# A change to a kernel

A Trainium2 kernel in raw Bass. Each change is traced through the code before it is run; then its result is given, and at the end why.

## The inputs

The reference program's inputs, by name, type and shape:

~~~text
x: float32 [4, 512, 512]
fside_BxS2xS2_0: float32 [4, 512, 512]
ctx_1024: float32 [4, 512, 256]
L0_attn_in_proj_weight: float32 [2048, 512]
L0_attn_conv1d_weight: float32 [1024, 1, 4]
L0_attn_x_proj_weight: float32 [160, 1024]
L0_attn_dt_proj_weight: float32 [1024, 128]
L0_attn_dt_proj_bias: float32 [1024]
L0_attn_A_log: float32 [1024, 16]
L0_attn_D: float32 [1024]
L0_attn_out_proj_weight: float32 [512, 1024]
L0_ffn_gate_w: float32 [16, 512]
L0_ffn_w1: float32 [16, 128, 512]
L0_ffn_w2: float32 [16, 512, 128]
L0_ffn_w3: float32 [16, 128, 512]
L0_ffn_ws_gate: float32 [512, 512]
L0_ffn_ws_up: float32 [512, 512]
L0_ffn_ws_down: float32 [512, 512]
L0_ffn_shared_gate_w: float32 [1, 512]
~~~

## The kernel

This version passes the check below. Parts that the changes do not touch are left out, as marked.

~~~python
from contextlib import ExitStack
import numpy as np
import concourse.bass as bass
from concourse import mybir
F32 = mybir.dt.float32
BF16 = mybir.dt.bfloat16
U32 = mybir.dt.uint32
ALU = mybir.AluOpType
ACT = mybir.ActivationFunctionType
AX = mybir.AxisListType
P = 128
B = 4
T = 512
D = 512
DI = 1024
NS = 16
DTR = 128
TAPS = 4
INT = 256
NE = 16
NSH = 4
TT = T // P
KD = D // P
NBLK = DI // P
UNITS = NBLK * NS
PAIRS = UNITS // 2
# ... lines 27 to 29 left out
W_RING = 4
TH = T // 2
SHARED = 2 * NSH
ROUTED = 2 * T // P + NE - 1
# ... lines 34 to 39 stand in the diff
MAGIC = 1.5 * 2.0 ** 23
W_SEQ = []
for _b in range(B + 1):
# ... lines 43 to 50 left out
W_POS = {key: n for n, key in enumerate(W_SEQ)}
# ... lines 52 to 64 left out
TAIL = 8
# ... lines 66 to 76 left out
GATHER_AT = PAIRS + TAIL - 2
COMBINE_AT = UNITS + TAIL - 2
# ... lines 79 to 91 left out
LINKS = {"A": 1 + 2 * NBLK, "LN": 8}
def build(nc, x, w_in, conv_w, xp_w, dt_w, dt_b, a_log, d_skip, out_w, gu_w, gu_wT, dn_w, dn_wT, gate_w,
          exp_w, out):
    with ExitStack() as ctx:
        def sb(name, shape, dt=F32):
            return ctx.enter_context(nc.sbuf_tensor(name, shape, dt))
        def sem(name):
            return ctx.enter_context(nc.semaphore(name))
        bc_dram = nc.dram_tensor("bc_dram", (2 * NS, T), F32, kind="Internal").ap()
        xs_dram = nc.dram_tensor("xs_dram", (ROUTED * P, D), F32, kind="Internal").ap()
        ys_dram = nc.dram_tensor("ys_dram", (ROUTED * P, D), F32, kind="Internal").ap()
# ... lines 103 to 118 left out
        ew_up = sb("ew_up", [P, UP_RING, 2 * D])
        ew_dn = sb("ew_dn", [P, DOWN_RING, D])
        x2 = sb("x2", [P, TT, D])
        x3T = sb("x3T", [P, KD, T])
        delta = sb("delta", [P, NBLK, T])
        u = sb("u", [P, NBLK, T])
        zg = sb("zg", [P, NBLK, T])
        BB = sb("BB", [P, NS, T])
        CB = sb("CB", [P, NS, T])
        du = sb("du", [P, 2, T])
        work = sb("work", [P, 6144])
        pairs = sb("pairs", [P, 4, T])
        etm = sb("etm", [P, 2, T + TAPS - 1])
        xn = sb("xn", [P, TT, D])
        xT = sb("xT", [P, KD, T])
        hm = sb("hm", [P, 2, T])
        st = sb("st", [P, TT, 6])
        mv = sb("mv", [P, TT, 2])
# ... lines 137 to 141 left out
        posi = sb("posi", [P, 2, TT], U32)
        tw = sb("tw", [P, 2, TT])
# ... lines 144 to 151 left out
        guw = CB[:, 0:4, :]
# ... lines 153 to 156 left out
        x1n = BB[:, 8:12, :]
        dnw = CB[:, 8:10, :].rearrange("p a (b i) -> p (a b) i", b=2)
# ... lines 159 to 165 left out
        eT = etf[:, T:2 * T].rearrange("p (s t) -> p s t", s=2)
        xs = hm
        xsT = [x3T[:, i, :].rearrange("p (k t) -> p k t", k=KD) for i in range(2)]
# ... lines 169 to 174 stand in the diff
        topi = rt[:, 224:256].bitcast(U32).rearrange("p (t e) -> p t e", t=TT)
        gm = rt[:, 256:280].rearrange("p (i t) -> p i t", i=6)
        first_tile = rt[:, 288:288 + NE + 1]
        behind = hm[0:1, 1, 0:ROUTED * NE].rearrange("p (s e) -> p s e", s=ROUTED)
# ... lines 179 to 181 left out
        bank = [ctx.enter_context(nc.psum_tensor(f"bank{i}", [P, 512], F32)) for i in range(8)]
        acc = bank[0:4]
        accb = [t[:, :].bitcast(BF16) for t in acc]
        down_ps = [bank[0], bank[3]]
# ... lines 186 to 197 left out
        def rows_bank(r):
            return bank[1] if r < 2 else bank[0]
        def width(v):
            return TH if v < SHARED else P
        R = bank[4:7]
        Y = bank[7]
        S = {n: sem(n) for n in (
# ... lines 205 to 209 left out
            "du_ready dbu_ready da_ready scan_done prod_done pair_ready pool_prod nsum_done y_done "
            "rows_ps rows_ready gu_done eth_ready t1_done t2_done down_done shared_done y_ready "
            "mix_done out_done zeros xs_zeroed scattered ys_back route_ready rank_ps route_done "
            "gate_sums gate_ready weights_ready skip_ready row_shifted "
# ... lines 214 to 219 stand in the diff
        down_in = [sem(f"down_in{i}") for i in range(DOWN_RING)]
# ... lines 221 to 226 stand in the diff
        class Chain:
            def __init__(self, eng, name, base):
                self.eng, self.sem, self.base, self.n = eng, S[name], base, 0
            def mark(self, ins):
                self.n += 1
                ins.then_inc(self.sem, 1)
            def wait(self):
                self.eng.wait_ge(self.sem, self.base + self.n)
            def __call__(self, ins):
                self.mark(ins)
                self.wait()
        def ring_uses(batches, i):
            return batches * ROUTED // 2 if (batches * ROUTED) % 2 == 0 else (batches * ROUTED + 1 - i) // 2
        block = ctx.enter_context(nc.Block())
        @block.sync
        def _(sp):
# ... lines 243 to 282 left out
            def expert(be, w):
                if w < SHARED:
                    return exp_w[NE + w % NSH]
                sp.wait_ge(S["route_done"], 2 * (be + 1))
                e = sp.value_load(te[0:1, w - SHARED:w - SHARED + 1], min_val=0, max_val=NE - 1)
                return exp_w[bass.DynSlice(e, 1), :, :].rearrange("o p d -> (o p) d")
# ... lines 289 to 316 left out
            def load_first_experts(be):
                for w in range(UP_RING):
                    load_up(be, w)
                for w in range(DOWN_RING):
                    load_down(be, w)
            def load_experts(be):
                for w in range(SHARED):
                    if w + UP_RING < SHARED:
                        load_up(be, w + UP_RING)
                    if w + DOWN_RING < SHARED:
                        load_down(be, w + DOWN_RING)
                sp.wait_ge(S["scattered"], 16 * 2 * TT * (be + 1))
                sp.wait_ge(S["weights_ready"], 2 * (be + 1))
                sp.wait_ge(S["dl_ps"], NBLK * min(be + 2, B))
                for j in range(ROUTED + 6):
                    if j == 3 and be + 2 < B:
                        load_x(be + 2)
                    if 0 <= j - 3 < ROUTED:
                        load_down(be, SHARED + j - 3)
                    if j < ROUTED:
                        load_rows(be, j)
                    if 0 <= j - 6 < ROUTED:
# ... lines 339 to 344 stand in the diff
                             (dtw, dt_w), (gatew, gate_w)):
                sp.dma_start(dst[:], src).then_inc(S["const_in"], 16)
            for b in range(B):
# ... lines 348 to 353 left out
                wait(sp, "q_ready", 4 * TT * (b - 1) + 2 * TT)
# ... lines 355 to 365 left out
                else:
                    load_x(1)
                    sp.wait_ge(S["zeros"], 1)
                    for r in range(ROUTED):
                        sp.dma_start(xs_dram[r * P:(r + 1) * P, :], x3T[:, 0, :]).then_inc(S["xs_zeroed"], 16)
                weights("o", b, 4, NBLK - 1)
                load_gate_up(b)
                if b + 1 < B:
                    weights("xi", b + 1, 0, 1)
                weights("o", b, NBLK - 1, NBLK)
                load_res(b)
# ... lines 377 to 385 stand in the diff
            nc.gpsimd.memset(ones[:], 1.0)
# ... lines 387 to 407 left out
            def norm(l):
                power("var_ready", l + 1, rstd[:], mv[:, :, 1], halfpow[:, 1, :], "rstd_ready")
                nc.gpsimd.tensor_tensor(row_shift[:], mv[:, :, 0], halfpow[:, 2, :], ALU.mult).then_inc(S["rstd_ready"], 1)
                pool.wait_ge(S["rstd_ready"], 2 * (l + 1))
                nc.gpsimd.tensor_tensor(row_shift[:], row_shift[:], rstd[:], ALU.mult).then_inc(S["row_shifted"], 1)
            def smooth(m, layer):
                kt = (KD, 2)[layer]
                power("s_arg", 2 * m + layer + 1, col[:, 4, 0:kt], col[:, 3, 0:kt], halfpow[:, 0, 0:kt], "s_pow")
# ... lines 416 to 428 left out
            def du_block(b, j):
                pool.wait_ge(S["delta_ready"], NBLK * b + j + 1)
                pool.wait_ge(S["u_ready"], NBLK * b + j + 1)
                wait(pool, "dbu_ready", PAIRS * b + NS // 2 * (j - 1))
                nc.gpsimd.tensor_tensor(du[:, j % 2, :], delta[:, j, :], u[:, j, :], ALU.mult
                                        ).then_inc(S["du_ready"], 1)
            def chunk(b, k):
# ... lines 436 to 438 left out
                wait(pool, "scan_done", UNITS * b + 2 * (k - CHUNK_SLOTS + 1))
                if k == 2:
                    pool.wait_ge(S["sum_ready"], NBLK * (b + 1))
# ... lines 442 to 447 stand in the diff
                    smooth(m, 0)
                    smooth(m, 1)
                if a is not None:
                    for i in range(4):
                        softplus_sum(a, i)
                    for i in range(4):
                        softplus_lost(a, i)
                    softplus_less(a, 0)
                    du_block(a, 0)
                    chunk(a, 0)
                    for i in range(1, 4):
                        softplus_less(a, i)
                if m is not None:
                    norm(2 * m + 1)
                if a is not None:
                    for i in range(4, 8):
                        softplus_sum(a, i)
            def scan_stage(b, scan, experts):
# ... lines 466 to 486 left out
                def scatter(i, t):
# ... lines 488 to 496 left out
                    nc.gpsimd.indirect_dma_start(xs_dram[:, :], bass.IndirectOffsetOnAxis(ap=posi[:, i, t:t + 1], axis=0),
                                                 xn[:, t, :], None).then_inc(S["scattered"], 16)
                def gather(i, t):
                    be = b - 1
                    if i == 0 and t == 0:
                        for s in range(2):
                            pool.wait_ge(ys_out[s], 16 * ring_uses(be + 1, s))
                        pool.wait_ge(S["gu_done"], VISITS * (be + 1))
                        pool.wait_ge(S["down_done"], VISITS * (be + 1))
                        pool.wait_ge(S["rows_ps"], ROUTED * (be + 1))
# ... lines 507 to 512 stand in the diff
                            du_block(b, k // (NS // 2) + 1)
# ... lines 514 to 520 left out
                    if experts:
# ... lines 522 to 524 left out
                            gate_weights()
                        for i in range(2):
# ... lines 527 to 541 stand in the diff
            def head(a, t):
                sc.wait_ge(S["a_tr_done"], TT * a + t + 1)
                if a > 0 and t == 0:
                    sc.wait_ge(S["nsum_done"], PAIRS * (a - 1) + NS // 2 * (NBLK - 2))
                nc.scalar.copy(xT[:, :, t * P:(t + 1) * P],
                               bank[0][:, :].rearrange("p (k t) -> p k t", k=KD)).then_inc(S["xT_ready"], 1)
# ... lines 548 to 594 left out
            def inverses(a, ms):
                for m in ms:
                    sc.wait_ge(S["sp_ln_ready"], NBLK * a + m + 1)
                    sc.wait_ge(S["sp_lost"], NBLK * a + m + 1)
                    nc.scalar.activation(sp_w[m % 4], sp_ln[m % 4], ACT.Exp, scale=-1.0
                                         ).then_inc(S["sp_inv_ready"], 1)
            def store(be):
                sc.wait_ge(S["mix_done"], 2 * TT * (be + 1))
# ... lines 603 to 608 stand in the diff
                    sc.wait_ge(S["delta_ready"], NBLK * b + j + 1)
                if c == 0:
                    sc.wait_ge(S["z_ready"], NBLK * (b + 1))
                    sc.wait_ge(S["relu_ready"], NBLK * (b + 1))
                if on_pool(q - RING):
                    wait(sc, "scan_done", q - RING + 1)
                else:
                    wait(sc, "prod_done", dve_products(q - RING + 1))
                nc.scalar.activation(R[q % RING][:, :], delta[:, j, :], ACT.Exp, scale=A_sb[:, j, n:n + 1]
                                     ).then_inc(S["da_ready"], 1)
            def scan_stage(b, scan, experts):
# ... lines 620 to 629 left out
                def router():
                    sc.wait_ge(S["ex_arg"], b)
                    nc.scalar.activation(pr[:, 0, :, :], pr[:, 0, :, :], ACT.Exp)
                    nc.scalar.activation(gm[:, 3, :], lg[:, :, NE], ACT.Exp, scale=-1.0).then_inc(S["ex_ready"], 1)
                def skip(j):
                    if j >= 2:
                        sc.wait_ge(S["nsum_done"], PAIRS * b + NS // 2 * (j - 1))
                    if j == NBLK - 2:
                        wait(sc, "rows_ps", ROUTED * b)
                        sc.wait_ge(S["bc_out"], 16 * (b + 1))
                    nc.scalar.activation(skip_diag(j), ident[:], ACT.Identity, scale=dsk[:, j:j + 1]
                                         ).then_inc(S["skip_ready"], 1)
# ... lines 642 to 647 stand in the diff
                    q, n = VISITS * (b - 1) + v, width(v)
                    sc.wait_ge(S["gu_done"], q + 1)
                    wait(sc, "t1_done", q - 1)
                    nc.scalar.activation(th[:, v % 2, 0:n], gu_bank(v)[:, 0:n], ACT.Tanh, scale=0.5
                                         ).then_inc(S["eth_ready"], 1)
# ... lines 653 to 663 stand in the diff
                        decay(b, p + 2)
                    if scan and p % NS == SKIP_AT and p // NS < NBLK:
# ... lines 666 to 683 left out
            def magic_rows(m, layer, side):
                src = ((x1n, guw), (act, dnw))[layer][side]
# ... lines 686 to 690 left out
            def row_norm(m, l):
                src, dst = ((xn, x1n), (x2, xn))[l % 2]
                sc.wait_ge(S["row_shifted"], l + 1)
                for t in range(TT):
                    nc.scalar.activation(dst[:, t, :], src[:, t, :], ACT.Identity, scale=rstd[:, t:t + 1],
                                         bias=row_shift[:, t:t + 1]).then_inc(S["xn_ready"], 1)
# ... lines 697 to 702 stand in the diff
                    nc.scalar.activation(hth[:, t, :], x1n[:, t, 0:INT], ACT.Silu).then_inc(S["hth_ready"], 1)
            def first():
# ... lines 705 to 734 left out
            def between(a, m):
# ... lines 736 to 782 left out
                row_norm(m, 2 * m + 1)
# ... lines 784 to 794 stand in the diff
                row_norm(m, 2 * m + 1)
            first()
            scan_stage(0, True, False)
            for b in range(1, B):
                between(b, b - 1)
# ... lines 800 to 806 stand in the diff
            def carrier():
                V.memset(rr[:, 0, 0:1], 0.0)
            def norm_stats(l, src, st, mv, var_ready, link):
# ... lines 810 to 815 stand in the diff
                link.wait()
                V.tensor_scalar(mv[:, :, 1], mv[:, :, 1], EPS_LN, None, ALU.add).then_inc(S[var_ready], 1)
                assert link.n == LINKS["LN"], ("LN", link.n)
# ... lines 819 to 827 left out
            def conv(a, m):
                link, xp = linkA[a], etm[:, m % 2, :]
# ... lines 830 to 832 left out
                for j in range(TAPS - 1):
                    ins = V.scalar_tensor_tensor(out=u[:, m, :], in0=xp[:, j:j + T], scalar=cw[:, m, j:j + 1],
# ... lines 835 to 853 left out
            def scan_stage(b, scan, experts):
# ... lines 855 to 889 left out
                def finish_shared(half):
                    ve.wait_ge(S["down_done"], VISITS * (b - 1) + NSH * (half + 1))
                    for i in range(TT // 2):
# ... lines 893 to 898 stand in the diff
                    if scan and p == 1:
                        for i in range(4, 8):
                            softplus(b, i)
                    if scan and 1 <= p <= UNITS and not on_pool(p - 1):
# ... lines 903 to 908 stand in the diff
                        if p == ROUTE_AT:
# ... lines 910 to 920 left out
                                expert_up(v)
# ... lines 922 to 930 stand in the diff
                        if p == NORM_AT:
                            head_shift(b + 1)
            def combine(be, i):
                if i == 0:
                    ve.wait_ge(S["ys_back"], 16 * 2 * TT * (be + 1))
                    ve.wait_ge(S["weights_ready"], 2 * (be + 1))
                for t in range(TT):
                    if i == 0:
                        ve.wait_ge(S["shared_done"], TT * be + t + 1)
                    else:
                        ve.wait_ge(S["mix_done"], 2 * TT * be + t + 1)
                    V.scalar_tensor_tensor(out=back[1 - i][t], in0=back[1 - i][t], scalar=tw[:, i, t:t + 1],
                                           in1=x2[:, t, :] if i == 0 else back[1][t],
                                           op0=ALU.mult, op1=ALU.add).then_inc(S["mix_done"], 1)
            linkX = Chain(ve, "linkX", 0)
            class Quant:
# ... lines 947 to 952 left out
                def reduce(self):
                    kt, link = self.kt, linkX
# ... lines 955 to 965 left out
                def smooth(self):
                    kt, link = self.kt, linkX
                    ve.wait_ge(S["s_pow"], self.r + 1)
                    link(V.tensor_scalar(col[:, 5, 0:kt], col[:, 4, 0:kt], EPS_Q, None, ALU.max))
                    link(V.reciprocal(col[:, 6, 0:kt], col[:, 5, 0:kt]))
# ... lines 971 to 975 left out
                def scale(self, side):
                    link = linkX
                    src, row = ((self.x, acc[1]), (self.w, acc[0]))[side]
                    r0 = TT * side
                    ve.wait_ge(S["sbc_ps"], 2 * self.r + side + 1)
                    if side == 1 and self.layer == 0:
                        ve.wait_ge(S["gu_in"], 16 * (self.b + 1))
                    for t in range(TT):
                        link.mark(V.tensor_tensor(src[:, t, :], src[:, t, :], row[:, 0:self.width], ALU.mult))
                    link.wait()
                def maxima(self, side):
# ... lines 987 to 992 stand in the diff
                    link(V.tensor_scalar(rr[:, 1, r0:r0 + TT], rr[:, 0, r0:r0 + TT], EPS_Q, 1.0 / QMAX,
                                         ALU.max, ALU.mult))
# ... lines 995 to 999 left out
                def integers(self, side):
                    for t in range(TT):
                        ve.wait_ge(S["mg_ready"], 2 * TT * self.r + TT * side + t + 1)
                        src, o = (self.x, self.w)[side][:, t, :], t * self.width
                        V.tensor_scalar(q_rows[side][:, o:o + self.width], src, MAGIC, QMAX,
                                        ALU.subtract, ALU.min).then_inc(S["q_ready"], 1)
                def transposed(self, side):
                    ve.wait_ge(S["qT_ps"], 2 * self.r + side + 1)
                    for k in range(0, self.kt, 2):
                        ins = V.tensor_scalar(q_cols[side][:, k * T:(k + 2) * T], accb[2 * side + k // 2][:, :],
                                              -QMAX, None, ALU.max)
                    ins.then_inc(S["qT_ready"], 1)
                def scaled(self, t, dst, ready):
                    if t == 0:
                        ve.wait_ge(S["wsc_ready"], self.r + 1)
                    ve.wait_ge(S["lin_ps"], TT * self.r + t + 1)
                    V.scalar_tensor_tensor(out=dst, in0=acc[t][:, :], scalar=rr[:, 1, t:t + 1], in1=wsc,
                                           op0=ALU.mult, op1=ALU.mult).then_inc(S[ready], 1)
            def residual(b):
                ve.wait_ge(S["o_used"], NBLK * (b + 1))
                ve.wait_ge(S["x_res"], 16 * (b + 1))
                ve.wait_ge(S["a_tr_done"], TT * min(b + 2, B))
                for t in range(TT):
                    V.tensor_tensor(xn[:, t, :], x1n[:, t, :], acc[t][:, :], ALU.add).then_inc(S["linkO"], 1)
            def column_scales(m, layer):
                wT, row, inv, kt, ready = ((guwT, 1, 2, KD, "guT_in"), (dnwT, 8, 7, 2, "dn_in"))[layer]
                link = linkX
                ve.wait_ge(S[ready], (16, 32)[layer] * (m + 1))
                for k in range(kt):
                    link.mark(V.tensor_reduce(col[:, row, k:k + 1], wT[:, k, :], AX.X, ALU.max,
                                              apply_absolute_value=True))
                link.wait()
                link(V.tensor_scalar(col[:, row, 0:kt], col[:, row, 0:kt], EPS_Q, None, ALU.max))
                link(V.reciprocal(col[:, inv, 0:kt], col[:, row, 0:kt]))
# ... lines 1034 to 1037 left out
            def second_residual(m, q):
                link_o = 3 * TT * m
                for t in range(TT):
                    q.scaled(t, acc[t][:, :], "linkO")
                for t in range(TT):
                    ve.wait_ge(S["linkO"], link_o + TT + t + 1)
                    V.tensor_tensor(x2[:, t, :], acc[t][:, :], xn[:, t, :], ALU.add).then_inc(S["linkO"], 1)
                ve.wait_ge(S["linkO"], link_o + 3 * TT)
            def row_stats(m, l):
                norm_stats(l, x2 if l % 2 else xn, st, mv, "var_ready", Chain(ve, "linkLN", LINKS["LN"] * l))
# ... lines 1048 to 1059 left out
            def between(a, m):
# ... lines 1061 to 1113 left out
                for i in range(4, 8):
# ... lines 1115 to 1124 stand in the diff
                q0.smooth()
                q0.diag(0)
# ... lines 1127 to 1133 stand in the diff
                q0.integers(1)
                q0.transposed(0)
                q0.transposed(1)
                for t in range(TT):
                    q0.scaled(t, x1n[:, t, :], "h_ready")
                gated_rows(m)
                q1.reduce()
                q1.smooth()
                q1.diag(0)
# ... lines 1143 to 1157 stand in the diff
                ve.wait_ge(S["lg_ps"], b + 1)
                linkG(V.tensor_reduce(gm[:, 0, :], lg[:, :, 0:NE], AX.X, ALU.max))
                V.tensor_tensor(pr[:, 0, :, :], lg[:, :, 0:NE], rows(gm[:, 0, :]), ALU.subtract
# ... lines 1161 to 1223 left out
        def _(pe):
# ... lines 1225 to 1283 left out
            def scan_stage(b, scan, experts):
# ... lines 1285 to 1304 left out
                def logits():
                    pe.wait_ge(S["x3_ready"], KD * b)
                    for t in range(TT):
                        for f in range(KD):
                            ins = mm(bank[0][:, t * (NE + 1):(t + 1) * (NE + 1)], x3T[:, f, t * P:(t + 1) * P],
                                     gatew[:, f, :], start=(f == 0), stop=(f == KD - 1))
                    ins.then_inc(S["lg_ps"], 1)
                def rank():
                    pe.wait_ge(S["route_ready"], 2 * b)
                    for i in range(2):
# ... lines 1315 to 1318 left out
                        for t in range(1, TT):
                            ins = mm(bank[3][:, (t + 1) * NE:5 * NE], ones[:], chosen[:, 0:(TT - t) * NE],
                                     start=False, stop=(i == 1 and t == TT - 1))
# ... lines 1322 to 1328 stand in the diff
                        pe.wait_ge(S["rows_ready"], n)
# ... lines 1330 to 1357 stand in the diff
                            pe.wait_ge(S["route_done"], 2 * b)
# ... lines 1359 to 1365 stand in the diff
                        if v == SHARED:
# ... lines 1367 to 1373 stand in the diff
                for p in range(UNITS + TAIL):
# ... lines 1375 to 1422 left out
            def linear(m, layer):
                r, kt = 2 * m + layer, (KD, 2)[layer]
                pe.wait_ge(S["qT_ready"], 2 * r + 2)
                for t in range(TT):
                    for f in range(kt):
                        ins = mm(acc[t][:, :], q_cols[0][:, f * T + t * P:f * T + (t + 1) * P],
                                 q_cols[1][:, f * T:(f + 1) * T], start=(f == 0), stop=(f == kt - 1))
                    ins.then_inc(S["lin_ps"], 1)
            def gated_rows(m):
                for t in range(TT):
                    pe.wait_ge(S["a_ready"], TT * m + t + 1)
                    for f in range(INT // P):
                        ins = nc.tensor.transpose(acc[f][:, t * P:(t + 1) * P], act[:, t, f * P:(f + 1) * P], ident[:])
                ins.then_inc(S["xc_ps"], 1)
            def mixer_part(m, k, t):
                if k == 0:
                    if t == 0 and m + 1 < B:
                        pe.wait_ge(S["xT_ready"], TT * (m + 2))
                    elif t == 0:
                        pe.wait_ge(S["rows_ready"], ROUTED * m)
                    elif t == 1 and m > 0:
                        pe.wait_ge(S["t2_done"], VISITS * m - 1)
                    elif t == 2:
                        wait(pe, "t2_done", VISITS * m)
                    elif t == 3:
                        wait(pe, "y_ready", ROUTED * m)
                pe.wait_ge(S["y_done"], NBLK * m + k + 1)
                weights_in("o", m, k)
                ins = mm(acc[t][:, :], zg[:, k, t * P:(t + 1) * P], wst[:, W_POS["o", m, k] % W_RING, :],
# ... lines 1452 to 1457 stand in the diff
            def first():
# ... lines 1459 to 1530 left out
            def last(m):
                mixer_out(m, NBLK - 1)
                norm_transposes(2 * m, x1n, acc, "xn_ready", "tr_done")
                diag_rows(m, 0, 0)
                diag_rows(m, 0, 1)
                scale_rows(m, 0)
                integers(m, 0, 0)
                integers(m, 0, 1)
                linear(m, 0)
                gated_rows(m)
                diag_rows(m, 1, 0)
                diag_rows(m, 1, 1)
                scale_rows(m, 1)
                integers(m, 1, 0)
                integers(m, 1, 1)
                linear(m, 1)
# ... lines 1547 to 1598 left out
~~~

## The check

Each version is built for the chip and then run in the instruction-level simulator with its race detector on. The run must end, and the outputs must be finite and agree with the reference within bounds. A version can fail by a data race, a semaphore race, a deadlock, NaN or inf, wrong values, a read of memory that it has not written, or a refusal by the build. The simulator fills memory that was never written with NaN and refuses most reads of bytes that still belong to an earlier tile.

## Change 1, to the kernel above

~~~diff
--- before.py
+++ after.py
@@ -34,6 +34,9 @@
 VISITS = SHARED + ROUTED
 UP_RING = 2
 DOWN_RING = 3
+LATE_RING = 14
+LATE_ROWS = 4
+LATE_AHEAD = 8
 EPS_LN = 1e-5
 EPS_Q = 1e-6
 QMAX = 127.0
@@ -169,6 +172,14 @@
         ys = [x3T[:, 2 + i, :] for i in range(2)]
         back = [[ew_up.rearrange("p s d -> p (s d)")[:, t * D:(t + 1) * D] for t in range(TT)],
                 [ew_dn[:, t, :] for t in range(TT - 1)] + [hm[:, 0, :]]]
+        BBf, CBf = (t.rearrange("p n t -> p (n t)") for t in (BB, CB))
+        late_w = ([BBf[:, i * 3 * D:(i + 1) * 3 * D] for i in range(5)] + [CBf[:, i * 3 * D:(i + 1) * 3 * D] for i in range(5)]
+                  + [work[:, i * 3 * D:(i + 1) * 3 * D] for i in range(4)])
+        late_shared = [t.rearrange("p m t -> p (m t)")[:, i * 3 * D:(i + 1) * 3 * D] for t in (delta, u) for i in range(2)]
+        late_xs = [zg[:, i, :] for i in range(LATE_ROWS)]
+        late_ys = [zg[:, LATE_ROWS + i, :] for i in range(LATE_ROWS)]
+        late_xsT = [pairs[:, i, :].rearrange("p (k t) -> p k t", k=KD) for i in range(LATE_ROWS)]
+        wrow = CB[:, 15, :]
         rt = hm[:, 0, :]
         pr = rt[:, 0:192].rearrange("p (i t e) -> p i t e", i=3, t=TT)
         top = rt[:, 192:224].rearrange("p (t e) -> p t e", t=TT)
@@ -214,6 +225,7 @@
             "x_res o_used guT_in gu_in dn_in var_ready rstd_ready xn_ready tr_done xc_ps s_arg s_pow diag_ready sbc_ps "
             "rinv_ready wdiag_ready mg_ready wsc_ps wsc_ready q_ready qT_ps qT_ready lin_ps h_ready hth_ready "
             "a_ready x3_ready lg_ps ex_arg ex_ready "
+            "late_shared_in o_row wrow_ready w_scaled x2_sum "
             "linkA linkAN linkLN linkX linkG linkO linkP").split()}
         w_in_s = [sem(f"w_in{i}") for i in range(W_RING)]
         up_in = [sem(f"up_in{i}") for i in range(UP_RING)]
@@ -221,6 +233,10 @@
         xs_in = [sem(f"xs_in{i}") for i in range(2)]
         ys_out = [sem(f"ys_out{i}") for i in range(2)]
         bcast = [sem(f"bcast{i}") for i in range(4)]
+        late_in = [sem(f"late_in{i}") for i in range(LATE_RING)]
+        late_xs_in = [sem(f"late_xs_in{i}") for i in range(LATE_ROWS)]
+        late_ys_out = [sem(f"late_ys_out{i}") for i in range(LATE_ROWS)]
+        late_back = [sem(f"late_back{i}") for i in range(TT)]
         def wait(eng, name, value):
             if value > 0:
                 eng.wait_ge(S[name], value)
@@ -339,6 +355,34 @@
                         store_rows(be, j - 6)
                     if 0 <= j - 1 < ROUTED:
                         load_up(be, SHARED + j - 1)
+            def load_late_shared():
+                sp.wait_ge(S["nsum_done"], PAIRS * B)
+                for w in range(NSH):
+                    sp.dma_start(late_shared[w], exp_w[NE + w]).then_inc(S["late_shared_in"], 16)
+            def load_late(r):
+                if r >= LATE_RING:
+                    sp.wait_ge(S["down_done"], VISITS * (B - 1) + SHARED + r - LATE_RING + 1)
+                sp.dma_start(late_w[r % LATE_RING], expert(B - 1, SHARED + r)).then_inc(late_in[r % LATE_RING], 16)
+            def load_late_rows(r):
+                if r >= LATE_ROWS:
+                    sp.wait_ge(S["rows_ps"], ROUTED * (B - 1) + r - LATE_ROWS + 1)
+                sp.dma_start(late_xs[r % LATE_ROWS], xs_dram[r * P:(r + 1) * P, :]).then_inc(late_xs_in[r % LATE_ROWS], 16)
+            def store_late_rows(r):
+                sp.wait_ge(S["y_ready"], ROUTED * (B - 1) + r + 1)
+                if r == 0:
+                    sp.wait_ge(S["ys_back"], 16 * 2 * TT * (B - 1))
+                sp.dma_start(ys_dram[r * P:(r + 1) * P, :], late_ys[r % LATE_ROWS]).then_inc(late_ys_out[r % LATE_ROWS], 16)
+            def load_late_experts():
+                for r in range(LATE_AHEAD):
+                    load_late(r)
+                sp.wait_ge(S["scattered"], 16 * 2 * TT * B)
+                for j in range(ROUTED + 6):
+                    if j < ROUTED:
+                        load_late_rows(j)
+                    if j + LATE_AHEAD < ROUTED:
+                        load_late(j + LATE_AHEAD)
+                    if 0 <= j - 6 < ROUTED:
+                        store_late_rows(j - 6)
             load_x(0)
             weights("xi", 0, 0, W_RING)
             for dst, src in ((cw, conv_w), (dtb, dt_b), (dsk, d_skip), (A_sb, a_log), (xpw, xp_w),
@@ -377,9 +421,9 @@
                 load_mlp_down(b)
                 if b + 1 < B:
                     weights("xi", b + 1, 1, 3)
-            load_first_experts(B - 1)
-            load_experts(B - 1)
-            sp.wait_ge(S["out_done"], 16 * B)
+            load_late_shared()
+            load_late_experts()
+            sp.wait_ge(S["out_done"], 16 * (B - 1) + 16 * TT)
         @block.gpsimd
         def _(pool):
             nc.gpsimd.memset(ident[:], 0.0).then_inc(S["zero_done"], 1)
@@ -442,6 +486,24 @@
                 nc.gpsimd.tensor_tensor(
                     dBu[:, k % CHUNK_SLOTS, :, :], du[:, j % 2:j % 2 + 1, :].broadcast_to([P, 2, T]),
                     BB[:, n0:n0 + 2, :], ALU.mult).then_inc(S["dbu_ready"], 1)
+            def scale_weights(m, layer):
+                width, src = ((D, guw), (INT, dnw))[layer]
+                if layer == 0:
+                    pool.wait_ge(S["gu_in"], 16 * (m + 1))
+                pool.wait_ge(S["wrow_ready"], layer + 1)
+                for t in range(TT):
+                    nc.gpsimd.tensor_tensor(src[:, t, :], src[:, t, :], wrow[:, 0:width], ALU.mult
+                                            ).then_inc(S["w_scaled"], 1)
+            def last(m):
+                norm(2 * m)
+                smooth(m, 0)
+                scale_weights(m, 0)
+                smooth(m, 1)
+                scale_weights(m, 1)
+                for t in range(TT - 1):
+                    pool.wait_ge(S["linkO"], 3 * TT * m + TT + t + 1)
+                    nc.gpsimd.tensor_tensor(x2[:, t, :], x2[:, t, :], xn[:, t, :], ALU.add).then_inc(S["x2_sum"], 1)
+                norm(2 * m + 1)
             def phase1(a, m):
                 if m is not None:
                     norm(2 * m)
@@ -507,6 +569,15 @@
                     nc.gpsimd.indirect_dma_start(back[1 - i][t], None, ys_dram[:, :],
                                                  bass.IndirectOffsetOnAxis(ap=posi[:, i, t:t + 1], axis=0)
                                                  ).then_inc(S["ys_back"], 16)
+                def late_gather(t):
+                    if t == 0:
+                        pool.wait_ge(S["out_done"], 16 * (B - 1))
+                        for s in range(LATE_ROWS):
+                            pool.wait_ge(late_ys_out[s], 16 * ((ROUTED + LATE_ROWS - 1 - s) // LATE_ROWS))
+                    for i in range(2):
+                        nc.gpsimd.indirect_dma_start(back[1 - i][t], None, ys_dram[:, :],
+                                                     bass.IndirectOffsetOnAxis(ap=posi[:, i, t:t + 1], axis=0)
+                                                     ).then_inc(late_back[t], 16)
                 for k in range(PAIRS + TAIL):
                     if scan and k < PAIRS:
                         if k % (NS // 2) == 5 and k // (NS // 2) + 1 < NBLK:
@@ -527,15 +598,18 @@
                             for t in range(TT):
                                 if k == SCATTER_AT + TT * i + t:
                                     scatter(i, t)
-                                if k == GATHER_AT + i:
+                                if scan and k == GATHER_AT + i:
                                     gather(i, t)
+                        if not scan and k == GATHER_AT:
+                            for t in range(TT):
+                                late_gather(t)
                     if scan and b + 1 < B and k == STATS_AT // 2 + 1:
                         head(b + 1)
             head(0)
             for b in range(B):
                 phase1(b, b - 1 if b > 0 else None)
                 scan_stage(b, True, b > 0)
-            phase1(None, B - 1)
+            last(B - 1)
             scan_stage(B, False, True)
         @block.scalar
         def _(sc):
@@ -603,6 +677,9 @@
                 sc.dma_start(out[be].rearrange("(t p) d -> p t d", p=P),
                              ew_up.rearrange("p s d -> p (s d)").rearrange("p (t d) -> p t d", t=TT)
                              ).then_inc(S["out_done"], 16)
+            def store_late(t):
+                sc.wait_ge(S["mix_done"], 2 * TT * (B - 1) + 2 * t + 2)
+                sc.dma_start(out[B - 1][t * P:(t + 1) * P, :], back[0][t]).then_inc(S["out_done"], 16)
             def decay(b, c):
                 j, n, q = c // NS, c % NS, UNITS * b + c
                 if n == 0:
@@ -642,6 +719,11 @@
                 def rows(r):
                     n = ROUTED * (b - 1) + r
                     sc.wait_ge(S["rows_ps"], n + 1)
+                    if b == B:
+                        if r >= LATE_ROWS:
+                            sc.wait_ge(S["gu_done"], VISITS * (b - 1) + SHARED + r - LATE_ROWS + 1)
+                        nc.scalar.copy(pairs[:, r % LATE_ROWS, :], rows_bank(r)[:, :]).then_inc(S["rows_ready"], 1)
+                        return
                     sc.wait_ge(S["gu_done"], VISITS * (b - 1) + SHARED + max(r - 1, 0))
                     nc.scalar.copy(x3T[:, n % 2, :], rows_bank(r)[:, :]).then_inc(S["rows_ready"], 1)
                 def tanh_g(v):
@@ -653,11 +735,16 @@
                 def y_rows(r):
                     n = ROUTED * (b - 1) + r
                     sc.wait_ge(S["down_done"], VISITS * (b - 1) + SHARED + r + 1)
+                    if b == B:
+                        if r >= LATE_ROWS:
+                            sc.wait_ge(late_ys_out[r % LATE_ROWS], 16 * (r // LATE_ROWS))
+                        nc.scalar.copy(late_ys[r % LATE_ROWS], down_ps[1][:, :]).then_inc(S["y_ready"], 1)
+                        return
                     if r >= 2:
                         sc.wait_ge(ys_out[n % 2], 16 * (ring_uses(b - 1, n % 2) + r // 2))
                     nc.scalar.copy(ys[n % 2], down_ps[1][:, :]).then_inc(S["y_ready"], 1)
                 if experts:
-                    for i in range(KD):
+                    for i in range(KD if scan else KD // 2):
                         x3(i)
                 for p in range(UNITS + TAIL):
                     if scan and RING <= p + 2 < UNITS:
@@ -697,6 +784,10 @@
             def weight_scales(m, layer):
                 sc.wait_ge(S["wsc_ps"], 2 * m + layer + 1)
                 nc.scalar.copy(wsc, acc[2][:, :]).then_inc(S["wsc_ready"], 1)
+            def weight_row(m, layer):
+                width = (D, INT)[layer]
+                sc.wait_ge(S["sbc_ps"], 2 * (2 * m + layer) + 2)
+                nc.scalar.copy(wrow[:, 0:width], acc[0][:, 0:width]).then_inc(S["wrow_ready"], 1)
             def gates(m):
                 for t in range(TT):
                     sc.wait_ge(S["h_ready"], TT * m + t + 1)
@@ -784,11 +875,13 @@
                 inverses(a, range(4, 8))
             def last(m):
                 row_norm(m, 2 * m)
+                weight_row(m, 0)
                 magic_rows(m, 0, 0)
                 magic_rows(m, 0, 1)
                 weight_scales(m, 0)
                 gates(m)
                 store(m - 1)
+                weight_row(m, 1)
                 magic_rows(m, 1, 0)
                 magic_rows(m, 1, 1)
                 weight_scales(m, 1)
@@ -800,7 +893,8 @@
                 scan_stage(b, True, True)
             last(B - 1)
             scan_stage(B, False, True)
-            store(B - 1)
+            for t in range(TT):
+                store_late(t)
         @block.vector
         def _(ve):
             V = nc.vector
@@ -810,6 +904,8 @@
                 for t in range(TT):
                     link.mark(V.bn_stats(st[:, t, :], src[:, t, :]))
                 link.wait()
+                means(st, mv, var_ready, link)
+            def means(st, mv, var_ready, link):
                 carrier()
                 for t in range(TT):
                     link.mark(V.bn_aggr(mv[:, t, :], st[:, t, :]))
@@ -893,6 +989,26 @@
                         t = half * TT // 2 + i
                         V.scalar_tensor_tensor(out=x2[:, t, :], in0=down_ps[i][:, :], scalar=sg[:, t:t + 1],
                                                in1=x2[:, t, :], op0=ALU.mult, op1=ALU.add).then_inc(S["shared_done"], 1)
+                def late_x3(i):
+                    if i == KD // 2:
+                        ve.wait_ge(S["tr_done"], 2 * b)
+                        ve.wait_ge(S["gu_done"], VISITS * (b - 1))
+                        for s in range(2):
+                            ve.wait_ge(ys_out[s], 16 * ring_uses(b - 1, s))
+                    V.tensor_copy(x3T[:, i, :], acc[i][:, :]).then_inc(S["x3_ready"], 1)
+                def late_combine(t):
+                    be = b - 1
+                    ve.wait_ge(late_back[t], 32)
+                    ve.wait_ge(S["weights_ready"], 2 * (be + 1))
+                    ve.wait_ge(S["shared_done"], TT * be + t + 1)
+                    V.scalar_tensor_tensor(out=back[1][t], in0=back[1][t], scalar=tw[:, 0, t:t + 1], in1=x2[:, t, :],
+                                           op0=ALU.mult, op1=ALU.add).then_inc(S["mix_done"], 1)
+                    ve.wait_ge(S["mix_done"], 2 * TT * be + 2 * t + 1)
+                    V.scalar_tensor_tensor(out=back[0][t], in0=back[0][t], scalar=tw[:, 1, t:t + 1], in1=back[1][t],
+                                           op0=ALU.mult, op1=ALU.add).then_inc(S["mix_done"], 1)
+                if not scan:
+                    for i in range(KD // 2, KD):
+                        late_x3(i)
                 for p in range(UNITS + TAIL):
                     if scan and p < UNITS:
                         scan_unit(p)
@@ -903,6 +1019,8 @@
                         product(p - 1)
                     if scan and p == UNITS + 1:
                         column_scales(b, 0)
+                        if b == B - 1:
+                            column_scales(b, 1)
                     if scan and p >= NS + Y_BEHIND and p % NS == Y_BEHIND:
                         gated(p // NS - 1)
                     if experts:
@@ -922,9 +1040,9 @@
                         for half in range(2):
                             if VISIT_AT[NSH * (half + 1) - 1] + FINISH_BEHIND == p:
                                 finish_shared(half)
-                        for i in range(2):
-                            if not scan and p == COMBINE_AT + i:
-                                combine(b - 1, i)
+                        if not scan and p == COMBINE_AT:
+                            for t in range(TT):
+                                late_combine(t)
                     if scan and b + 1 < B:
                         if p == STATS_AT:
                             head_stats(b + 1)
@@ -987,6 +1105,8 @@
                     link = linkX
                     src, r0 = (self.x, self.w)[side], TT * side
                     for t in range(TT):
+                        if side == 1 and self.b == B - 1:
+                            ve.wait_ge(S["w_scaled"], TT * self.layer + t + 1)
                         link.mark(V.tensor_reduce(rr[:, 0, r0 + t:r0 + t + 1], src[:, t, :], AX.X, ALU.max,
                                                   apply_absolute_value=True))
                     link.wait()
@@ -1115,10 +1235,25 @@
                     lost(a, i)
             def last(m):
                 q0, q1 = Quant(m, 0), Quant(m, 1)
-                residual(m)
-                ve.wait_ge(S["linkO"], 3 * TT * m + TT)
-                row_stats(m, 2 * m)
-                column_scales(m, 1)
+                link = Chain(ve, "linkLN", LINKS["LN"] * 2 * m)
+                ve.wait_ge(S["x_res"], 16 * (m + 1))
+                ve.wait_ge(S["a_tr_done"], TT * B)
+                def first_residual(t):
+                    if t < TT - 1:
+                        ve.wait_ge(S["o_row"], (TT - 1) * m + t + 1)
+                    else:
+                        ve.wait_ge(S["o_used"], NBLK * (m + 1))
+                    V.tensor_tensor(xn[:, t, :], x1n[:, t, :], acc[t][:, :], ALU.add).then_inc(S["linkO"], 1)
+                def first_stats(t):
+                    ve.wait_ge(S["linkO"], 3 * TT * m + t + 1)
+                    link.mark(V.bn_stats(st[:, t, :], xn[:, t, :]))
+                first_residual(0)
+                for t in range(1, TT):
+                    first_residual(t)
+                    first_stats(t - 1)
+                first_stats(TT - 1)
+                link.wait()
+                means(st, mv, "var_ready", link)
                 combine(m - 1, 0)
                 combine(m - 1, 1)
                 q0.reduce()
@@ -1127,7 +1262,6 @@
                 q0.diag(1)
                 q0.scale(0)
                 q0.maxima(0)
-                q0.scale(1)
                 q0.maxima(1)
                 q0.weight_diag()
                 q0.integers(0)
@@ -1143,15 +1277,25 @@
                 q1.diag(1)
                 q1.scale(0)
                 q1.maxima(0)
-                q1.scale(1)
                 q1.maxima(1)
                 q1.weight_diag()
                 q1.integers(0)
                 q1.integers(1)
                 q1.transposed(0)
                 q1.transposed(1)
-                second_residual(m, q1)
-                row_stats(m, 2 * m + 1)
+                for t in range(TT):
+                    q1.scaled(t, x2[:, t, :], "linkO")
+                ve.wait_ge(S["linkO"], 3 * TT * m + 2 * TT)
+                V.tensor_tensor(x2[:, TT - 1, :], x2[:, TT - 1, :], xn[:, TT - 1, :], ALU.add).then_inc(S["linkO"], 1)
+                link = Chain(ve, "linkLN", LINKS["LN"] * (2 * m + 1))
+                for t in (0, 1, 3, 2):
+                    if t == TT - 1:
+                        ve.wait_ge(S["linkO"], 3 * TT * m + 2 * TT + 1)
+                    else:
+                        ve.wait_ge(S["x2_sum"], t + 1)
+                    link.mark(V.bn_stats(st[:, t, :], x2[:, t, :]))
+                link.wait()
+                means(st, mv, "var_ready", link)
             def rows(ap):
                 return ap.rearrange("p (t o) -> p t o", o=1).broadcast_to([P, TT, NE])
             def logits(b):
@@ -1322,7 +1466,11 @@
                     ins.then_inc(S["rank_ps"], 1)
                 def row_transposes(r):
                     n = ROUTED * (b - 1) + r
-                    pe.wait_ge(xs_in[n % 2], 16 * (n // 2 + 1))
+                    src = late_xs[r % LATE_ROWS] if b == B else xs[:, n % 2, :]
+                    if b == B:
+                        pe.wait_ge(late_xs_in[r % LATE_ROWS], 16 * (r // LATE_ROWS + 1))
+                    else:
+                        pe.wait_ge(xs_in[n % 2], 16 * (n // 2 + 1))
                     if r == 0:
                         pe.wait_ge(S["t2_done"], VISITS * (b - 1) + SHARED - 1)
                     else:
@@ -1330,28 +1478,42 @@
                     if r == 2:
                         pe.wait_ge(S["shared_done"], TT * b)
                     for k in range(KD):
-                        ins = nc.tensor.transpose(rows_bank(r)[:, k * P:(k + 1) * P], xs[:, n % 2, k * P:(k + 1) * P],
+                        ins = nc.tensor.transpose(rows_bank(r)[:, k * P:(k + 1) * P], src[:, k * P:(k + 1) * P],
                                                   ident[:])
                     ins.then_inc(S["rows_ps"], 1)
                 def gate_up(v, part):
                     q, n = VISITS * (b - 1) + v, width(v)
+                    if b == B:
+                        w = late_shared[v % NSH] if v < SHARED else late_w[(v - SHARED) % LATE_RING]
+                        wT = late_xsT[(v - SHARED) % LATE_ROWS]
+                    else:
+                        w, wT = ew_up[:, q % UP_RING, :], xsT[(ROUTED * (b - 1) + v - SHARED) % 2]
                     if part == 0:
-                        pe.wait_ge(up_in[q % UP_RING], 16 * (q // UP_RING + 1))
+                        if b < B:
+                            pe.wait_ge(up_in[q % UP_RING], 16 * (q // UP_RING + 1))
+                        elif v < SHARED:
+                            pe.wait_ge(S["late_shared_in"], 16 * NSH)
+                        else:
+                            r = v - SHARED
+                            pe.wait_ge(late_in[r % LATE_RING], 16 * (r // LATE_RING + 1))
                         wait(pe, "t2_done", q if v == SHARED else q - 1)
                         if v >= SHARED:
                             pe.wait_ge(S["rows_ready"], ROUTED * (b - 1) + v - SHARED + 1)
                     for k in range(KD):
-                        rhs = (x3T[:, k, v // NSH * TH:(v // NSH + 1) * TH] if v < SHARED else
-                               xsT[(ROUTED * (b - 1) + v - SHARED) % 2][:, k, :])
+                        rhs = x3T[:, k, v // NSH * TH:(v // NSH + 1) * TH] if v < SHARED else wT[:, k, :]
                         ins = mm(gu_bank(v)[:, part * n:(part + 1) * n],
-                                 ew_up[:, q % UP_RING, part * D + k * P:part * D + (k + 1) * P], rhs,
+                                 w[:, part * D + k * P:part * D + (k + 1) * P], rhs,
                                  start=(k == 0), stop=(k == KD - 1))
                     if part == 1:
                         ins.then_inc(S["gu_done"], 1)
                 def down(v):
                     q = VISITS * (b - 1) + v
                     pe.wait_ge(S["t2_done"], q + 1)
-                    pe.wait_ge(down_in[q % DOWN_RING], 16 * (q // DOWN_RING + 1))
+                    if b == B:
+                        w = (late_shared[v % NSH] if v < SHARED else late_w[(v - SHARED) % LATE_RING])[:, 2 * D:3 * D]
+                    else:
+                        w = ew_dn[:, q % DOWN_RING, :]
+                        pe.wait_ge(down_in[q % DOWN_RING], 16 * (q // DOWN_RING + 1))
                     if v < SHARED:
                         if v == 0:
                             pe.wait_ge(S["ex_ready"], b)
@@ -1359,7 +1521,7 @@
                         elif v == NSH:
                             pe.wait_ge(S["shared_done"], TT * (b - 1) + TT // 2)
                         for t in range(TT // 2):
-                            ins = mm(down_ps[t][:, :], eT[:, v % 2, t * P:(t + 1) * P], ew_dn[:, q % DOWN_RING, :],
+                            ins = mm(down_ps[t][:, :], eT[:, v % 2, t * P:(t + 1) * P], w,
                                      start=(v % NSH == 0), stop=(v % NSH == NSH - 1))
                         ins.then_inc(S["down_done"], 1)
                     else:
@@ -1367,7 +1529,7 @@
                             pe.wait_ge(S["shared_done"], TT * b)
                         else:
                             pe.wait_ge(S["y_ready"], ROUTED * (b - 1) + v - SHARED)
-                        mm(down_ps[1][:, :], eT[:, v % 2, 0:P], ew_dn[:, q % DOWN_RING, :],
+                        mm(down_ps[1][:, :], eT[:, v % 2, 0:P], w,
                            start=True, stop=True).then_inc(S["down_done"], 1)
                 if experts:
                     norm_transposes(2 * b - 1, xn, acc, "xn_ready", "tr_done")
@@ -1452,6 +1614,8 @@
                          start=(k == 0), stop=(k == NBLK - 1))
                 if t == TT - 1:
                     ins.then_inc(S["o_used"], 1)
+                elif k == NBLK - 1:
+                    ins.then_inc(S["o_row"], 1)
             def mixer_out(m, k):
                 for t in range(TT):
                     mixer_part(m, k, t)
~~~

### Trace

1. Hunks in order.
- Constants: LATE_RING 14, LATE_ROWS 4, LATE_AHEAD 8.
- Views over BB, CB, work, delta, u, zg and pairs, plus `wrow` in CB[15].
- New semaphores, among them late_in, late_xs_in, late_ys_out, late_back, o_row, wrow_ready, w_scaled and x2_sum.
- SP: late loads and stores; final out_done is 16*(B-1)+16*TT.
- Pool: `scale_weights`, `last`, `late_gather`.
- ACT: `weight_row`, `store_late`, late branches in `rows` and `y_rows`, half of x3.
- DVE: `means`, `late_x3`, `late_combine`, `column_scales(b, 1)` moved earlier, residual and stats split by row, `scale(1)` dropped.
- PE: late operands and `o_row`.

2. Shapes. ROUTED = 8+15 = 23 and VISITS = 31. BBf and CBf have 8192 columns; five slots of 1536 end at 7680. `wrow` is columns 7680..8191, so it misses the late slots. work is 4*1536 = 6144 exactly. delta and u have 4096 columns, with slots ending at 3072. Only views are added, so SBUF does not grow.

3. Can a late load overwrite a live buffer? `load_late(0)` goes through `expert`, which waits `route_done` 2*B. Routing follows logits of the last MLP, so guw, dnw, x1n and wrow are past use. In earlier batches the expert stage runs beside the scan and phase 1, so its own buffers must be apart from BB, CB, work, zg, delta and u. late_shared waits `nsum_done` PAIRS*B. The printed products and decays feed those sums, while the PE skip lines are left out. The Trainium skill's TensorE page says MATMULs complete in program order, so skip matmuls ahead of the final sum are covered. zg rows wait for scattered; pairs is written after rows_ps, behind the PE's pair sums.

4. Ring order on SP. r=0..7 load first. At j=5 r=13 loads; at j=6 r=14 waits down_done for routed visit 0. Row r=4 waits rows_ps of row 0. `y_rows(r)` waits for the store of r-4, issued at j=r+2. Ahead of that store stand rows_ps of row r-2, down_done of r-4 and y_ready of r-4. None of these requires y of r. For r=10, the store of 6 is at j=12, behind rows_ps of row 8 and down of 6: no cycle. At j=22 the last row loads; the remaining iterations only store.

5. Are the counts and reuse safe? late_in uses value 16 for r<14 and 32 for r>=14. The second load follows the down that followed its first wait. late_xs_in similarly follows rows_ps. The gather totals `(ROUTED+3-s)//4` are 6,6,6,5, matching rows 0..22. pairs slot r%4 waits for gate-up r-4. late_ys also waits its own store. These counts close.

6. ys_dram: the first late store waits ys_back 16*2*TT*(B-1), so old gathers are finished. `late_gather` waits all row stores before reading. Its ew_up and ew_dn destinations wait `out_done` 16*(B-1), after the previous combine.

7. Can `late_gather(3)`, i=0, overwrite live routing data? It writes `back[1][3]`, which is hm[:,0,:], also `rt`. The removed expert path waited `weights_ready` before xs overwrote hm; neither the new SP path nor `late_gather` does. The visible pool loop calls `gate_weights()` ahead of the gather, and the late stores come after much later work, but its body and increments are left out. If its last read of gm is a pool instruction, queue position helps the issue but is not proof of completion. The deciding lines are left out, so this remains a risk.

8. Final combine. For t=0 the two gathers give late_back 32, the first DVE operation raises mix_done to 2*TT*be+1, the second waits for it, and the store waits +2. For t=3 the wait is +7 and the store +8. x2 is guarded by shared_done t+1. Store increments total 16*TT and cannot precede the gather that needs the older out_done count.

9. x3. ACT takes banks 0 and 1, DVE banks 2 and 3. DVE waits tr_done, gu_done and both ys_out totals, with ring_uses(3,0)=35 and ring_uses(3,1)=34. Both engines together raise x3_ready by KD, and PE waits the full KD*b. Separate banks satisfy the PSUM page's collision rule.

10. First residual. In the last batch m=3, o_row has 9 earlier increments. Row 0 waits 10, row 2 waits 12, row 3 waits o_used. PE row groups are in different banks. The t=0 part at k=7 follows all k=0 parts. Four bn_stats and four bn_aggr marks give link.n 8, equal to LINKS["LN"].

11. Weight scaling. ACT copies acc[0] after `sbc_ps` 2*r+2. Pool reads SBUF wrow, legal for GpSimd, and increments w_scaled four times per layer. DVE maxima wait 1..4, then 5..8. Before layer 1 wrow is rewritten, maxima for layer 0 and its whole quantisation chain have passed. dnw arrival is covered by DVE's dn_in wait, then col, diag, sbc_ps and wrow_ready. PE reuses acc[0] only after q_ready, which follows w_scaled. The remaining users of CB[15] are in omitted lines.

12. Could the earlier `column_scales(b,1)` deadlock? At p=UNITS+1 DVE waits dn_in 128 while gated(7) may still be ahead. SP reaches `load_mlp_down` after the load of `o` block 7, whose ring predecessor is `o` block 3. y_done for block 3 is already available, and all DVE products are issued. The printed chain does not need gated(7). The waits inside `load_mlp_down` and the mixer's exact place are left out, so a cycle is possible but not shown.

13. Second residual. q1.scaled raises linkO by four. Pool adds rows 0..2 at counts TT+1..TT+3; DVE adds row 3 after 2*TT. Stats order 0,1,3,2 waits x2_sum 1,2, linkO 2*TT+1, and x2_sum 3. row_norm overwrites xn only after var_ready, hence after pool's reads. The dropped acc round trip leaves the same sum.

14. Forecast: the printed counters and aliases agree, with no certain fault. The riskiest access is the hm gather, where pool's earlier gate_weights and the late_ys_out waits are the nearest closing lines; the dn_in wait is next. A pass is the likelier result.

Verdict before the run: it passes the check (chance of passing: 66 in 100).

### Result

The version failed with a data race.

~~~text
RaceCondition: Single-core race (core 0)
WRITE(hm) without proper synchronization with prior op READ(hm) which is Pool instruction #699, but this WRITE is only synchronized with Pool instructions through #690. The current op is SDMA packets on SWDGE queue 0 (qPoolDynamic) engines 0,1,2,3,4,5,6,7,8,9,10,11,12,13,14,15 (#62 on engine 0).
Prior Instruction I-5615 :  PL TensorTensor wait:S[mix_done]>=24 out=[dt.float32@tw_set:[[8, 128], [1, 4]]] in=[dt.float32@hm_set+192:[[1024, 128], [8, 4]], dt.float32@hm_set+276:[[1024, 128], [1, 4]]] op=AluOpType.mult  update:S[weights_ready]++1
Current Instruction I-5642 :  PL DMACopy out=[dt.float32@hm_set:[[1024, 128], [1, 512]]] in=[dt.float32@ys_dram_set:[[512, 2944], [1, 512]], dt.uint32@posi_set+3:[[8, 128], [1, 1]], R[Pool_last_index_5640]] queue=qPoolDynamic mode=Copy oob_is_err=True cce_op=AluOpType.bypass single_packet=False ant_dge_precooked=False  update:S[late_back3]+=16
~~~

## Trying a fix

Step 7 names this fault. Instruction 5642 is `late_gather(3)` with i=0, signalling `late_back3`. Instruction 5615 reads `hm` at 192 and 276, and raises `weights_ready`. Pool is synchronized through #690, not #699. `late_gather` must wait for `weights_ready` 2*B.

~~~diff
--- before.py
+++ after.py
@@ -572,4 +572,5 @@
                 def late_gather(t):
                     if t == 0:
+                        pool.wait_ge(S["weights_ready"], 2 * B)
                         pool.wait_ge(S["out_done"], 16 * (B - 1))
                         for s in range(LATE_ROWS):
~~~

The wait holds all late gathers until both last-batch increments of `weights_ready` have arrived, including the one from 5615. The total 2*B equals the `2 * (be + 1)` that `late_combine` waits for with be = B-1. Instruction 5615 stands before 5642, so a deadlock is unlikely. What remains is a fault hidden in the final combine or store, or another reader of `hm` in left-out lines; the printed counts there close. Chance of passing: 88 in 100.

The patched version passed the check.

The run confirms that the wait orders the reads of `hm` before the gather, and that no second fault stood behind it in the check; the patched version was not run on a chip. The patch cures the fault. It holds all eight late gathers, though only the one into `back[1][3]` writes `hm`; a wait at `t == TT - 1` would leave the six gathers of rows 0 to 2 free, but no run tested that place.

## Why change 1 failed

The rule, from the message and agreeing with the GPSIMD and DMA pages of the Trainium skill, is that issue order on the Pool queue does not by itself show an earlier Pool instruction complete when Pool issues a later DMA over the same bytes: that takes a wait or an explicit drain.

In the passing kernel `load_experts` waits `weights_ready` 2*(be+1) before `load_rows`; the later row stores raise `ys_out`, for which `gather` waits. `load_late_experts` keeps the `scattered` wait without the one on `weights_ready`, so the `late_ys_out` waits carry no such order.

On a chip nothing orders the pair by semaphore, but the wait for 23 stored rows probably leaves much time between them. Whether a run would be harmed is unclear; no chip run is given.

The trace in hindsight. Step 7 reached the right bytes and the removed wait, and wrote that queue position "is not proof of completion", yet filed it as "a risk" because a body was left out. Step 14 then offered "the late_ys_out waits" as closing lines without tracing what they inherit; they do not close the pair, and its "no certain fault" was false. For the last batch the printed lines wait on `weights_ready` only in DVE's `late_combine`, behind its wait for `late_back[t]`, and no printed wait of `late_gather` depends on that. The recounts of steps 4, 5, 9 and 10 hold: 23 rows, totals 6, 6, 6, 5, `ring_uses` 35 and 34, and `o_row` waits 10 and 12. The lines behind the possible cycle in step 12 are in the patched version too, and that version ran to the end.

To carry over. When a new load path replaces one that held a semaphore wait, list every later access that inherited order from that wait, including a Pool-issued DMA over bytes an earlier Pool instruction reads, since the queue itself does not order their completion.
